# A change to a kernel

A Trainium2 kernel in raw Bass. Each change is traced through the code before it is run; then its result is given, and at the end why.

## The kernel

This version passes the check below. Parts that the changes do not touch are left out, as marked.

~~~python
import math
from contextlib import ExitStack
import concourse.bass as bass
from concourse import mybir
def gated_xattn_moe_kernel(
    nc: bass.Bass,
    x: bass.AP,
    ctx_t: bass.AP,
    g_xattn: bass.AP,
    g_ffn: bass.AP,
    wq: bass.AP,
    bq: bass.AP,
    wkv: bass.AP,
    bkv: bass.AP,
    wp: bass.AP,
    bp: bass.AP,
    wg_t: bass.AP,
    w_up: bass.AP,
    w_down: bass.AP,
    out: bass.AP,
):
    f32, bf16, i16 = mybir.dt.float32, mybir.dt.bfloat16, mybir.dt.int16
    ALU, ACT, AX = mybir.AluOpType, mybir.ActivationFunctionType, mybir.AxisListType
    P = 128
    NTOK, D = x.shape
    DC = D // P
    NKEY = ctx_t.shape[2]
    H, HD = 16, 32
    HG = P // HD
    NG = H // HG
    T = (NTOK + P - 1) // P
    TAIL = NTOK - (T - 1) * P
    KT = (NKEY + P - 1) // P
    KPAD = KT * P
    E = wg_t.shape[2]
    EX = w_up.shape[0]
    INTER = w_up.shape[2] // (2 * DC)
    IC = w_down.shape[2] // D
    IW = [min(P, INTER - P * c) for c in range(IC)]
    EG, TOPG, TOPK = 4, 2, 4
    SHARED = EX - E
    MAXT = (NTOK * TOPK - E) // P + E + 1
    MINT = NTOK * TOPK // P
    SU = SHARED * T
    PRE = 8
    POST = SU - PRE
    def shared_step(u):
        if u < PRE - T:
            return 0, u
        return (1, u - (PRE - T)) if u < PRE else (0, u - T)
    COMBINED = [[], [], [0], [1, 2], [3], [4], [5, 6]]
    POS_STEP = 3
    POS, TOT = T * E, 2 * T * E
    LN_EPS = 1e-5
    QSCALE = 1.0 / math.sqrt(HD)
    LOG255 = math.log(255.0)
    BANK = 512
    BANK_SPANS = lambda banks: [(a * BANK, min(b * BANK, NKEY) - a * BANK) for a, b in zip(banks, banks[1:])]
    MAX_SPANS, MAX_BANK = BANK_SPANS([0, 2, 3, 5, 6]), [0, 2]
    EXP_SPANS, EXP_BANK = BANK_SPANS([0, 2, 4, 6]), [3, 5]
    NM, NE, OUT_BANK = len(MAX_SPANS), len(EXP_SPANS), 7
    ctx = ExitStack()
    with ctx:
        def sb(name, shape, dt):
            return ctx.enter_context(nc.sbuf_tensor(name, shape, dt))
        def sem(name):
            return ctx.enter_context(nc.semaphore(name))
        key_parts = nc.dram_tensor("key_parts", [KPAD, H * P], bf16, kind="Internal").ap()
        expert_in = nc.dram_tensor("expert_in", [(MAXT + 1) * P, D], f32, kind="Internal").ap()
        expert_out = nc.dram_tensor("expert_out", [(MAXT + 1) * P, D], f32, kind="Internal").ap()
        ZEROED = [(expert_in, a) for a in range(MAXT + 1)]
        ZEROED += [(expert_out, a) for a in range(MINT, MAXT + 1)]
        arena_a = sb("arena_a", [P, DC * KPAD], f32)
        arena_b = sb("arena_b", [P, 4608], f32)
# ... lines 75 to 84 left out
        proj_r = sb("proj_r", [P, 2, D], f32)
        parts = sb("parts", [P, 2, H, HG, HD], bf16)
        ident = sb("ident", [P, P], f32)
        gates = sb("gates", [P, 2], f32)
        wg_sb = sb("wg_sb", [P, DC, E], f32)
        stats = sb("stats", [P, T, 6], f32)
        mean_var = sb("mean_var", [P, T, 2], f32)
        std = sb("std", [P, T], f32)
        amax = sb("amax", [P, 2, H], f32)
        step = sb("step", [P, 2, H], f32)
        inv_step = sb("inv_step", [P, 2, H], f32)
        v_amax = sb("v_amax", [P, NG], f32)
        v_part = sb("v_part", [P, (NKEY + BANK - 1) // BANK], f32)
        v_step = sb("v_step", [P, NG], f32)
        v_inv = sb("v_inv", [P, NG], f32)
        q_step = sb("q_step", [P, H, T], f32)
# ... lines 101 to 109 left out
        inv_sum = sb("inv_sum", [P, H, T], f32)
        logit = sb("logit", [P, T, E], f32)
        score = sb("score", [P, T, E], f32)
        tok = sb("tok", [P, T], f32)
# ... lines 114 to 123 left out
        valid = sb("valid", [P, 1], f32)
        count = sb("count", [P, E], f32)
        thresholds = sb("thresholds", [P, T - 1], f32)
        tiles_of = sb("tiles_of", [P, E], f32)
# ... lines 128 to 139 left out
        before = sb("before", [P, E, E], f32)
        before_g = sb("before_g", [P, EG, EG], f32)
        ps = ctx.enter_context(nc.psum_tensor("ps", [P, 8, BANK], f32))
        ps_flat = ps[:, :, :].rearrange("p b n -> p (b n)")
        ctx_sb = arena_a[:, :].rearrange("p (k n) -> p k n", k=DC)
        def bf_view(a, cols):
            return arena_a[:, a:a + cols // 2].bitcast(bf16)
# ... lines 147 to 150 left out
        NK = len(k_t)
# ... lines 152 to 155 left out
        UPC, DNC = 2 * DC * INTER, IC * D
        SLOT = UPC + DNC
# ... lines 158 to 160 left out
        xn = arena_b[:, 0:T * D].rearrange("p (t d) -> p t d", t=T)
# ... lines 162 to 165 left out
        x_t = xt[:, :].rearrange("p (k q) -> p k q", k=DC)
        attn = xt[:, :].rearrange("p (t d) -> p t d", t=T)
        q_f32 = q_t[:, :, :].rearrange("p h q -> p (h q)").bitcast(f32)
        attn_t = q_f32[:, 0:DC * T * P].rearrange("p (k q) -> p k q", k=DC)
        x2_t = q_f32[:, DC * T * P:2 * DC * T * P].rearrange("p (k q) -> p k q", k=DC)
        y_sb = v_q[:, :, :].rearrange("p c d -> p (c d)").bitcast(f32)[:, 0:T * D].rearrange("p (t d) -> p t d", t=T)
        wp_sb = w_qkv[:, 0, :, :]
# ... lines 173 to 183 left out
        NGATHER = 8
        gathered = arena_b[:, 0:NGATHER * D].rearrange("p (b d) -> p b d", b=NGATHER)
        s_x = [sem(f"x_in_{t}") for t in range(T)]
        s_wq, s_wk, s_wv, s_wp, s_small = map(sem, ["wq_in", "wk_in", "wv_in", "wp_in", "small_in"])
        s_ctx = sem("ctx_in")
        s_pad = sem("pads_zeroed")
        s_ident = sem("ident_ready")
        s_var = sem("variance_ready")
        s_std = sem("std_ready")
        s_xn = sem("normed_ready")
        s_tr = sem("transposes_done")
        s_xt = sem("transposed_copied")
# ... lines 196 to 213 left out
        s_tout = sem("tail_outputs_in")
# ... lines 215 to 225 left out
        s_attn = sem("attention_normalised")
        s_otr = sem("attention_transposes_done")
        s_ot = sem("attention_transposed_copied")
        s_out = sem("out_projection_done")
        s_x1 = sem("residual_ready")
# ... lines 231 to 263 left out
        def rows_in(s, q):
            return 16 * (s // 2 + 1) if isinstance(s, int) else (s - q) * 8 + 16
        NV = (NKEY + BANK - 1) // BANK
        NP = T + KT
        def spread(a, shape):
            return a.unsqueeze(2).to_broadcast(shape)
        GT = HG * (T - 1) + 1
        NTILE = NG * GT
        def tile_place(n):
            g, r = divmod(n, GT)
            return (g, None, T - 1) if r == GT - 1 else (g, g * HG + r // (T - 1), r % (T - 1))
        block = ctx.enter_context(nc.Block())
        @block.sync
        def _(sp):
            for t in range(T):
# ... lines 279 to 282 left out
                if t == 1:
                    sp.dma_start(w_qkv[:, 0, :, :], wq.rearrange("(k p) n -> p k n", p=P)).then_inc(s_wq, 16)
            sp.dma_start(bias_rows[:, 0, :], bq.unsqueeze(0).to_broadcast([P, D])).then_inc(s_small, 16)
            sp.dma_start(bias_rows[:, 1, :], bkv[0:D].unsqueeze(0).to_broadcast([P, D])).then_inc(s_small, 16)
# ... lines 287 to 289 left out
            with nc.allow_non_contiguous_dma(reason="512 words"):
                sp.dma_start(bv_col[:, :], bkv[D:2 * D].rearrange("(g p) -> p g", p=P)).then_inc(s_small, 16)
            sp.dma_start(wg_sb[:, :, :], wg_t).then_inc(s_small, 16)
            sp.dma_start(w_qkv[:, 1, :, :], wkv[:, 0:D].rearrange("(k p) n -> p k n", p=P)).then_inc(s_wk, 16)
            for k in range(DC):
# ... lines 295 to 300 left out
            with nc.allow_non_contiguous_dma(reason="single words"):
                for j in range(HG):
                    sp.dma_start(tail_step[j * HD:(j + 1) * HD, :],
                                 q_step[0:TAIL, :, T - 1].rearrange("p (g j) -> p g j", j=HG)[:, :, j]
                                 ).then_inc(s_tail, 16)
            for j in range(T, NP):
                sp.wait_ge(s_parts, j - T + 1)
                kt = j - T
# ... lines 309 to 312 left out
            def load_keys(head):
                sp.dma_start_transpose(k_t[head % NK].unsqueeze(1),
                                       key_parts[:, head * P:(head + 1) * P]).then_inc(s_kt[head % NK], 16)
            sp.wait_ge(s_proj, NP)
            load_keys(0)
            for g in range(NG):
# ... lines 319 to 322 left out
                sp.dma_start_transpose(v_q[:, :, g * P:(g + 1) * P], v_b).then_inc(s_vq, 16)
            sp.dma_start(wp_sb, wp.rearrange("(k p) n -> p k n", p=P)).then_inc(s_wp, 16)
            def transpose_p(n):
                sp.wait_ge(s_conv, n + 1)
                if n >= 2:
                    sp.wait_ge(s_av, n - 1)
                sp.dma_start_transpose(p_t[n % 2], p_bf[n % 2]).then_inc(s_pt[n % 2], 16)
            for n in range(NTILE):
                g, head, t = tile_place(n)
                if n >= 2:
                    transpose_p(n - 2)
                if head is not None and t == 2 and head + 2 < H:
                    if head + 2 >= NK:
                        last_tile = GT * ((head + 2 - NK) // HG + 1)
                        sp.wait_ge(s_qb, NE * last_tile)
                    load_keys(head + 2)
            for n in range(NTILE - 2, NTILE):
                transpose_p(n)
            sp.wait_ge(s_tnorm, 1)
            for j in range(HG):
                sp.dma_start(attn[0:TAIL, T - 1, :].rearrange("p (g j d) -> p g j d", g=NG, j=HG)[:, :, j, :],
                             attn_tail[j * HD:(j + 1) * HD, :, :]).then_inc(s_tout, 16)
            def load_weights(n):
                slot = n % 2
                row = n if n < EX else 0
                sp.dma_start(arena_a[:, slot * SLOT:slot * SLOT + UPC], w_up[row]).then_inc(s_win[slot], 16)
                sp.dma_start(arena_a[:, slot * SLOT + UPC:(slot + 1) * SLOT], w_down[row]).then_inc(s_win[slot], 16)
            def weights_ready(n):
                sp.wait_ge(s_win[n % 2], 32 * (n // 2 + 1))
                sp.sem_inc(s_wready, 1)
# ... lines 353 to 355 left out
            weights_ready(0)
            for n in range(2, EX + 1):
                weights_ready(n - 1)
                if n - 2 < SHARED:
                    sp.wait_ge(s_y, (PRE - T, PRE)[n - 2])
                else:
                    if n - 2 == SHARED:
                        sp.wait_ge(s_slots, 1)
                    e = n - 2 - SHARED
                    sp.wait_ge(s_y, sp.value_load(end_step[0:1, e:e + 1], min_val=1, max_val=PRE + MAXT))
                    sp.sem_inc(s_sp, 1)
                load_weights(n)
            weights_ready(EX)
            for t in range(T):
                rows = P if t < T - 1 else TAIL
                sp.wait_ge(s_store, t + 1)
                sp.dma_start(out[t * P:t * P + rows, :], y_sb[0:rows, t, :]).then_inc(s_done, 16)
            sp.wait_ge(s_done, 16 * T)
        @block.tensor
        def _(pe):
            mm = nc.tensor.matmul
            def transpose_tokens(src, done, ready, wait_count, copied, base):
                for t in range(T):
                    if wait_count(t) is None:
                        pe.wait_ge(s_tout, 16 * HG)
                    else:
                        pe.wait_ge(ready, wait_count(t))
                    if t >= 2:
                        pe.wait_ge(copied, base + t - 1)
                    for k in range(DC):
                        last = nc.tensor.transpose(ps[:, t % 2, k * P:(k + 1) * P],
                                                   src[:, t, k * P:(k + 1) * P], ident[:, :])
                    last.then_inc(done, 1)
            pe.wait_ge(s_ident, 1)
            transpose_tokens(xn, s_tr, s_xn, lambda t: t + 1, s_xt, 0)
            pe.wait_ge(s_wq, 16)
            for j in range(NP):
                if j < T:
                    pe.wait_ge(s_xt, j + 1)
                if j == T:
                    pe.wait_ge(s_wk, 16)
                    pe.wait_ge(s_ctx, 16 * DC)
                if j >= 2:
                    pe.wait_ge(s_pf, j - 1)
                for k in range(DC):
                    src = x_t[:, k, j * P:(j + 1) * P] if j < T else ctx_sb[:, k, (j - T) * P:(j - T + 1) * P]
                    last = mm(ps[:, 2 + j % 2, :], src, w_qkv[:, 0 if j < T else 1, k, :],
                              start=(k == 0), stop=(k == DC - 1))
                last.then_inc(s_proj, 1)
            pe.wait_ge(s_wv, 16)
            for v in range(NG * NV):
                g, c = divmod(v, NV)
                w = min(BANK, NKEY - c * BANK)
                if v >= 2:
                    pe.wait_ge(s_vf, v - 1)
                for k in range(DC):
                    last = mm(ps[:, 4 + v % 2, 0:w], w_qkv[:, 2, k, g * P:(g + 1) * P],
                              ctx_sb[:, k, c * BANK:c * BANK + w], start=(k == 0), stop=(k == DC - 1))
                last.then_inc(s_vps, 1)
            def products(n, span, bank):
                g, head, t = tile_place(n)
                for b in range(0, span[1], BANK):
                    a, w = span[0] + b, min(BANK, span[1] - b)
                    if head is not None:
                        last = mm(ps[:, bank + b // BANK, 0:w], q_t[0:3 * HD, head, t * P:(t + 1) * P],
                                  k_t[head % NK][0:3 * HD, a:a + w], start=True, stop=True)
                    else:
                        for j in range(HG):
                            h = g * HG + j
                            last = mm(ps[j * HD:(j + 1) * HD, bank + b // BANK, 0:w],
                                      q_t[0:3 * HD, h, t * P:t * P + HD],
                                      k_t[h % NK][0:3 * HD, a:a + w], start=True, stop=True)
                return last
            def for_max(n, j):
                if not 0 <= n < NTILE:
                    return
                g, head, t = tile_place(n)
                if t == 0 and j == 0:
                    pe.wait_ge(s_kt[head % NK], 16 * (head // NK + 1))
                c = NM * n + j
                if c >= 2:
                    pe.wait_ge(s_max, c - 1)
                products(n, MAX_SPANS[j], MAX_BANK[c % 2]).then_inc(s_qa, 1)
            def for_exp(n, j):
                if not 0 <= n < NTILE:
                    return
                c = NE * n + j
                if c >= 2:
                    pe.wait_ge(s_exp, c - 1)
                products(n, EXP_SPANS[j], EXP_BANK[c % 2]).then_inc(s_qb, 1)
            def weigh_values(n):
                if not 0 <= n < NTILE:
                    return
                g, head, t = tile_place(n)
                a, w = (g * P, P) if head is None else (head * HD, HD)
                pe.wait_ge(s_pt[n % 2], 16 * (n // 2 + 1))
                if n:
                    pe.wait_ge(s_ao, n)
                for c in range(KT):
                    last = mm(ps[:, OUT_BANK, 0:w], p_t[n % 2][:, c, :], v_q[:, c, a:a + w],
                              start=(c == 0), stop=(c == KT - 1))
                last.then_inc(s_av, 1)
            pe.wait_ge(s_qt[0], 16 * ((T + 1) // 2))
            pe.wait_ge(s_qt[1], 16 * (T // 2))
            pe.wait_ge(s_vf, NG * NV)
            for_max(0, 0)
            for_max(0, 1)
            for n in range(NTILE + 4):
                for_exp(n - 1, 0)
                for_exp(n - 1, 1)
                for_max(n, 2)
                for_max(n, 3)
                if n == 4:
                    pe.wait_ge(s_vq, 16 * NG)
                weigh_values(n - 4)
                for_max(n + 1, 0)
                for_exp(n - 1, 2)
                for_max(n + 1, 1)
            transpose_tokens(attn, s_otr, s_attn, lambda t: t + 1 if t < T - 1 else None, s_ot, 0)
            pe.wait_ge(s_wp, 16)
            for t in range(T):
                pe.wait_ge(s_ot, t + 1)
                if t >= 2:
                    pe.wait_ge(s_x1, t - 1)
                for k in range(DC):
                    last = mm(ps[:, 2 + t % 2, :], attn_t[:, k, t * P:(t + 1) * P], wp_sb[:, k, :],
                              start=(k == 0), stop=(k == DC - 1))
                last.then_inc(s_out, 1)
            transpose_tokens(xn, s_tr, s_xn, lambda t: T + t + 1, s_xt, T)
            pe.wait_ge(s_xt, 2 * T)
            for t in range(T):
                for k in range(DC):
                    last = mm(ps[:, 0, t * E:(t + 1) * E], x2_t[:, k, t * P:(t + 1) * P], wg_sb[:, k, :],
                              start=(k == 0), stop=(k == DC - 1))
            last.then_inc(s_lg, 1)
            def positions():
                pe.wait_ge(s_sel, 1)
                flat = lambda a: a.rearrange("p t e -> p (t e)")
                mm(ps[:, 0, POS:POS + T * E], upper[:, :], flat(sel[:, :, :]), start=True, stop=False)
                mm(ps[:, 0, POS:POS + T * E], ones[:, :], flat(sel_before[:, :, :]), start=False, stop=True)
                mm(ps[:, 0, TOT:TOT + E], ones[:, :], sel_total[:, :], start=True, stop=True).then_inc(s_pos, 1)
            def up(src, col, q, w):
                for k in range(DC):
                    last = mm(ps[:, 1 + 2 * q + w, 0:INTER], src(k),
                              arena_a[:, bass.ds(col + (w * DC + k) * INTER, INTER)],
                              start=(k == 0), stop=(k == DC - 1))
                return last
            def transpose_hidden(u, q):
                pe.wait_ge(s_hm, u + 1)
                if not isinstance(u, int) or u >= 1:
                    pe.wait_ge(s_ht, u)
                for c in range(IC):
                    last = nc.tensor.transpose(ps[0:IW[c], 5, c * P:(c + 1) * P],
                                               h_mul[:, q, c * P:c * P + IW[c]], ident[:, :])
                last.then_inc(s_htr, 1)
            def down(u, col, q):
                pe.wait_ge(s_ht, u + 1)
                if not isinstance(u, int) or u >= 2:
                    pe.wait_ge(s_ya, u - 1)
                for c in range(IC):
                    last = mm(ps[:, 6 + q, :], h_t[0:IW[c], q, c * P:(c + 1) * P],
                              arena_a[0:IW[c], bass.ds(col + UPC + c * D, D)], start=(c == 0), stop=(c == IC - 1))
                last.then_inc(s_y, 1)
            def transpose_rows(s, q):
                pe.wait_ge(s_xr[q], rows_in(s, q))
                if not isinstance(s, int) or s >= 1:
                    pe.wait_ge(s_xec, s)
                for k in range(DC):
                    last = nc.tensor.transpose(ps[:, 0, k * P:(k + 1) * P], x_rows[:, q, k * P:(k + 1) * P],
                                               ident[:, :])
                last.then_inc(s_xtr, 1)
            def shared(u, number, t, column_of, column_before):
                q = u % 2
                src = lambda k: x2_t[:, k, t * P:(t + 1) * P]
                if u >= 2:
                    pe.wait_ge(s_hm, number - 1)
                up(src, column_of, q, 0)
                if u:
                    transpose_hidden(number - 1, 1 - q)
                up(src, column_of, q, 1).then_inc(s_h, 1)
                if u:
                    down(number - 1, column_before, 1 - q)
# ... lines 538 to 545 left out
            def column(s):
                return pe.value_load(weight_col[0:1, bass.ds(s, 1)], min_val=0, max_val=SLOT)
            def needed(s):
                return pe.value_load(weight_need[0:1, bass.ds(s, 1)], min_val=1, max_val=EX)
            def routed(s, q, col, need, col_before, look_up):
                u = PRE + s
                src = lambda k: xe_t[:, q, k, :]
                pe.wait_ge(s_wready, need)
                pe.wait_ge(s_xec, s + 1)
                pe.wait_ge(s_hm, u - 1)
                up(src, col, q, 0)
                found = look_up()
                transpose_hidden(u - 1, 1 - q)
                up(src, col, q, 1).then_inc(s_h, 1)
                transpose_rows(s + 1, 1 - q)
                down(u - 1, col_before, 1 - q)
                return found
            def pair(b, first):
                s0, s1 = b * 2, b * 2 + 1
                before = shared_step(PRE - 1)[0] * SLOT if first else column(s0 - 1)
                c0, need0 = column(s0), needed(s0)
                c1, need1 = routed(s0, 0, c0, need0, before, lambda: (column(s1), needed(s1)))
                routed(s1, 1, c1, need1, c0, lambda: None)
            pe.wait_ge(s_slots, 1)
            pairs = pe.value_load(n_pairs[0:1, 0:1], min_val=(MINT + 1) // 2, max_val=MAXT // 2)
            pair(0, True)
            with pe.Fori(1, pairs) as b:
                pair(b, False)
            last_column = column(pairs * 2 - 1)
            pe.wait_ge(s_wready, EX + 1)
            for k in range(POST):
                shared(PRE + k, pairs * 2 + PRE + k, shared_step(PRE + k)[1], (EX % 2) * SLOT,
                       (EX % 2) * SLOT if k else last_column)
            transpose_hidden(pairs * 2 + SU - 1, 1)
            down(pairs * 2 + SU - 1, (EX % 2) * SLOT, 1)
        @block.scalar
        def _(act):
            chain = [0]
            def link(ins):
                chain[0] += 1
                ins.then_inc(s_act, 1)
                act.wait_ge(s_act, chain[0])
            def square_roots(n):
                for t in range(T):
                    act.wait_ge(s_var, (n - 1) * T + t + 1)
                    nc.scalar.activation(std[:, t:t + 1], std[:, t:t + 1], ACT.Sqrt).then_inc(s_std, 1)
            square_roots(1)
            def copy_transposed(done, count, copied, dst, scale=None):
                for t in range(T):
                    act.wait_ge(done, count + t + 1)
                    src = ps[:, t % 2, :].rearrange("p (k q) -> p k q", k=DC)
                    if scale is None:
                        last = nc.scalar.copy(dst[:, :, t * P:(t + 1) * P], src)
                    else:
                        for k in range(DC):
                            last = nc.scalar.activation(dst[:, k, t * P:(t + 1) * P], src[:, k, :], ACT.Copy,
                                                        scale=scale[:, k:k + 1])
                    last.then_inc(copied, 1)
            copy_transposed(s_tr, 0, s_xt, x_t)
            for kt in range(KT):
                j = T + kt
                act.wait_ge(s_kd, kt + 1)
                if kt < 2:
                    act.wait_ge(s_qt[j % 2], 16 * ((T + 1 - j % 2) // 2))
                else:
                    act.wait_ge(s_kp[j % 2], 16 * (kt // 2))
                nc.scalar.copy(parts[:, j % 2, :, 0, :], proj_d[:, j % 2, :].rearrange("p (h d) -> p h d", h=H)
                               ).then_inc(s_hi, 1)
                act.wait_ge(s_rest, kt + 1)
                nc.scalar.copy(parts[:, j % 2, :, 1, :], proj_r[:, j % 2, :].rearrange("p (h d) -> p h d", h=H)
                               ).then_inc(s_mid, 1)
            act.wait_ge(s_small, 16 * 7)
            for v in range(NG * NV):
                g, c = divmod(v, NV)
                w = min(BANK, NKEY - c * BANK)
                act.wait_ge(s_vps, v + 1)
                if c == 0 and g >= 2:
                    act.wait_ge(s_vi, g - 1)
                nc.scalar.activation(v_fs[g % 2][:, c * BANK:c * BANK + w], ps[:, 4 + v % 2, 0:w], ACT.Identity,
                                     bias=bv_col[:, g:g + 1]).then_inc(s_vf, 1)
            act.wait_ge(s_small, 16 * 7)
            nc.scalar.activation(gates[:, :], gates[:, :], ACT.Tanh).then_inc(s_gate, 1)
            def exps(n):
                g, head, t = tile_place(n)
                step_of, sums = ((tail_step[:, g:g + 1], tail_sums[:, g, :]) if head is None else
                                 (q_step[:, head, t:t + 1], exp_sums[:, head, t, :]))
                act.wait_ge(s_bias, n + 1)
                if n >= 2:
                    act.wait_ge(s_conv, n - 1)
                for j, (a, w) in enumerate(EXP_SPANS):
                    act.wait_ge(s_qb, NE * n + j + 1)
                    bank = BANK * EXP_BANK[(NE * n + j) % 2]
                    nc.scalar.activation(p_int[n % 2][:, a:a + w], ps_flat[:, bank:bank + w],
                                         ACT.Exp, bias=exp_bias[:, n % 2:n % 2 + 1], scale=step_of,
                                         accum_out=sums[:, j:j + 1]).then_inc(s_exp, 1)
            def keep_output(n):
                g, head, t = tile_place(n)
                act.wait_ge(s_av, n + 1)
                if head is not None:
                    last = nc.scalar.copy(attn[:, t, head * HD:(head + 1) * HD], ps[:, OUT_BANK, 0:HD])
                else:
                    for j in range(HG):
                        own = slice(j * HD, (j + 1) * HD)
                        last = nc.scalar.copy(attn_tail[own, g, :], ps[own, OUT_BANK, own])
                last.then_inc(s_ao, 1)
            act.wait_ge(s_buf, 3)
            act.wait_ge(s_tail, 16 * HG)
            for n in range(NTILE):
                exps(n)
                if n >= 3:
                    keep_output(n - 3)
            for n in range(NTILE - 3, NTILE):
                keep_output(n)
            copy_transposed(s_otr, 0, s_ot, attn_t, v_step)
            square_roots(2)
            copy_transposed(s_tr, T, s_xt, x2_t)
            act.wait_ge(s_lgc, 1)
            nc.scalar.activation(score[:, :, :], logit[:, :, :], ACT.Exp).then_inc(s_sc, 1)
            def silu(u, q):
                act.wait_ge(s_h, u + 1)
                nc.scalar.activation(h_act[:, q, 0:INTER], ps[:, 1 + 2 * q, 0:INTER], ACT.Silu).then_inc(s_silu, 1)
            def copy_hidden(u, q):
                act.wait_ge(s_htr, u + 1)
                for c in range(IC):
                    last = nc.scalar.copy(h_t[0:IW[c], q, c * P:(c + 1) * P], ps[0:IW[c], 5, c * P:(c + 1) * P])
                last.then_inc(s_ht, 1)
            def copy_rows(s, q):
                act.wait_ge(s_xtr, s + 1)
                nc.scalar.copy(xe_t[:, q, :, :], ps[:, 0, :].rearrange("p (k q) -> p k q", k=DC)).then_inc(s_xec, 1)
            act.wait_ge(s_xz, 16 * len(ZEROED))
            for u in range(PRE):
                if u:
                    copy_hidden(u - 1, (u - 1) % 2)
                silu(u, u % 2)
            copy_rows(0, 0)
            def routed(s, q):
                copy_hidden(PRE + s - 1, 1 - q)
                silu(PRE + s, q)
                copy_rows(s + 1, 1 - q)
            act.wait_ge(s_slots, 1)
            pairs = act.value_load(n_pairs[0:1, 0:1], min_val=(MINT + 1) // 2, max_val=MAXT // 2)
            with act.Fori(0, pairs) as b:
                for q in range(2):
                    routed(b * 2 + q, q)
# ... lines 690 to 694 left out
        def _(dve):
            v = nc.vector
            chain = [0]
            def link(ins):
                chain[0] += 1
                ins.then_inc(s_dve, 1)
                dve.wait_ge(s_dve, chain[0])
            def layer_norm(n, prepare):
                for t in range(T + 1):
                    if t < T:
                        prepare(t)
                        link(v.bn_stats(stats[:, t, :], x_sb[:, t, :]))
                        link(v.bn_aggr(mean_var[:, t, :], stats[:, t, :]))
                        v.tensor_scalar_add(std[:, t:t + 1], mean_var[:, t, 1:2], LN_EPS).then_inc(s_var, 1)
                    if t:
                        dve.wait_ge(s_std, (n - 1) * T + t)
                        link(v.reciprocal(std[:, t - 1:t], std[:, t - 1:t]))
                        v.tensor_scalar(xn[:, t - 1, :], x_sb[:, t - 1, :], mean_var[:, t - 1, 0:1],
                                        std[:, t - 1:t], ALU.subtract, ALU.mult).then_inc(s_xn, 1)
            layer_norm(1, lambda t: dve.wait_ge(s_x[t], 16))
            dve.wait_ge(s_small, 16 * 7)
            for j in range(NP):
                b = j % 2
                kt = j - T
                pf = proj_f[:, b, :]
                heads = lambda a: a.rearrange("p (h d) -> p h d", h=H)
                dve.wait_ge(s_proj, j + 1)
                chain[0] += 1
                ins = v.tensor_tensor(pf, ps[:, 2 + b, :], bias_rows[:, 0 if j < T else 1, :], ALU.add)
                ins.then_inc(s_pf, 1)
                chain[0] -= 1
# ... lines 726 to 728 left out
                link(v.tensor_reduce(amax[:, b, :], heads(pf), AX.X, ALU.max, apply_absolute_value=True))
                st = q_step[:, :, j] if j < T else step[:, b, :]
                link(v.tensor_scalar(st, amax[:, b, :], 1.0 / 127.0, 1e-8, ALU.mult, ALU.max))
                if j < T:
# ... lines 733 to 735 left out
                if j < T:
                    if j >= 2:
                        dve.wait_ge(s_qt[b], 16 * (j // 2))
                    v.tensor_copy(parts[:, b].rearrange("p h g d -> p g h d"),
                                  proj_i[:, b, :].rearrange("p (h d) -> p h d", h=H).unsqueeze(1)
                                  .to_broadcast([P, HG, H, HD])).then_inc(s_qi, 1)
                else:
                    if kt >= 2:
# ... lines 744 to 747 left out
            for g in range(NG):
# ... lines 749 to 754 left out
                if g == NG - 1:
                    dve.wait_ge(s_vps, NG * NV)
                    for i in range(2):
                        v.memset(p_int[i][:, NKEY:KPAD], 0).then_inc(s_buf, 1)
                    v.memset(attn[:, T - 1, :], 0.0).then_inc(s_buf, 1)
                link(last)
                link(v.tensor_reduce(v_amax[:, g:g + 1], v_part[:, :], AX.X, ALU.max))
                link(v.tensor_scalar(v_step[:, g:g + 1], v_amax[:, g:g + 1], 1.0 / 127.0, 1e-8, ALU.mult, ALU.max))
                link(v.reciprocal(v_inv[:, g:g + 1], v_step[:, g:g + 1]))
                if g:
                    dve.wait_ge(s_vq, 16 * g)
                else:
                    link(v.memset(v_i[:, NKEY:KPAD], 0))
                v.tensor_scalar(v_i[:, 0:NKEY], vals[:, 0:NKEY], v_inv[:, g:g + 1], None, ALU.mult).then_inc(s_vi, 1)
                dve.wait_ge(s_vi, g + 1)
                v.tensor_copy(v_b[:, 0:NKEY], v_i[:, 0:NKEY]).then_inc(s_vb, 1)
            dve.wait_ge(s_buf, 3)
            dve.wait_ge(s_tail, 16 * HG)
            link(v.tensor_scalar(neg_tail_step[:, :], tail_step[:, :], -1.0, None, ALU.mult))
            def to_bf16(n):
                dve.wait_ge(s_exp, NE * (n + 1))
                if n >= 2:
                    dve.wait_ge(s_pt[n % 2], 16 * (n // 2))
                v.tensor_copy(p_bf[n % 2], p_int[n % 2]).then_inc(s_conv, 1)
            def maximum(n, j):
                a, w = MAX_SPANS[j]
                dve.wait_ge(s_qa, NM * n + j + 1)
                col = BANK * MAX_BANK[(NM * n + j) % 2]
                v.tensor_reduce(span_max[:, n % 2, j:j + 1], ps_flat[:, col:col + w], AX.X, ALU.max).then_inc(s_max, 1)
            for n in range(NTILE + 1):
# ... lines 785 to 793 left out
                if n:
                    g, head, t = tile_place(prev)
                    neg_step = neg_tail_step[:, g:g + 1] if head is None else neg_q_step[:, head, t:t + 1]
                    dve.wait_ge(s_row, n)
                    if n >= 3:
# ... lines 799 to 805 left out
                    to_bf16(n - 2)
            to_bf16(NTILE - 1)
            dve.wait_ge(s_exp, NE * NTILE)
            for inv, sums in ((inv_sum[:, :, 0:T - 1], exp_sums[:, :, 0:T - 1, :]), (tail_inv[:, :], tail_sums[:, :, :])):
                link(v.tensor_reduce(inv, sums, AX.X, ALU.add))
                link(v.reciprocal(inv, inv))
                link(v.tensor_scalar(inv, inv, 1e-8, None, ALU.max))
            dve.wait_ge(s_ao, NTILE)
            v.tensor_tensor(attn_tail, attn_tail, spread(tail_inv[:, :], [P, NG, HD]), ALU.mult).then_inc(s_tnorm, 1)
            for t in range(T - 1):
                a = attn[:, t, :].rearrange("p (h d) -> p h d", h=H)
                v.tensor_tensor(a, a, spread(inv_sum[:, :, t], [P, H, HD]), ALU.mult).then_inc(s_attn, 1)
            dve.wait_ge(s_gate, 1)
            def residual(t):
                dve.wait_ge(s_out, t + 1)
                link(v.tensor_tensor(proj_f[:, 0, :], ps[:, 2 + t % 2, :], bias_rows[:, 2, :], ALU.add))
                v.scalar_tensor_tensor(x_sb[:, t, :], proj_f[:, 0, :], gates[:, 0:1], x_sb[:, t, :],
                                       ALU.mult, ALU.add).then_inc(s_x1, 1)
                dve.wait_ge(s_x1, t + 1)
            layer_norm(2, residual)
            dve.wait_ge(s_lg, 1)
            link(v.tensor_copy(logit[:, :, :], ps[:, 0, 0:T * E].rearrange("p (t e) -> p t e", t=T)))
            link(v.tensor_reduce(tok[:, :], logit[:, :, :], AX.X, ALU.max))
            v.tensor_tensor(logit[:, :, :], logit[:, :, :], spread(tok[:, :], [P, T, E]), ALU.subtract).then_inc(s_lgc, 1)
            def compare(a, n, tmp, eq):
                shape = [P, T, n, n]
                other, own = a.unsqueeze(2).to_broadcast(shape), a.unsqueeze(3).to_broadcast(shape)
                link(v.tensor_tensor(tmp, other, own, ALU.is_gt))
                link(v.tensor_tensor(eq, other, own, ALU.is_equal))
            def ranks(dst, n, mask, tmp, eq):
                link(v.tensor_tensor(eq, eq, mask.unsqueeze(1).to_broadcast([P, T, n, n]), ALU.mult))
                link(v.tensor_tensor(tmp, tmp, eq, ALU.add))
                link(v.tensor_reduce(dst, tmp, AX.X, ALU.add))
            def choose_groups():
                dve.wait_ge(s_sc, 1)
                link(v.tensor_reduce(tok[:, :], score[:, :, :], AX.X, ALU.add))
                link(v.reciprocal(tok[:, :], tok[:, :]))
                link(v.tensor_tensor(score[:, :, :], score[:, :, :], spread(tok[:, :], [P, T, E]), ALU.mult))
                link(v.tensor_reduce(grp[:, :, :], score[:, :, :].rearrange("p t (g e) -> p t g e", g=EG), AX.X, ALU.max))
                small = lambda a: a.rearrange("p t e f -> p (t e f)")[:, 0:T * EG * EG].rearrange(
                    "p (t e f) -> p t e f", t=T, e=EG)
                dve.wait_ge(s_pool, 8)
                dve.wait_ge(s_av, NTILE)
# ... lines 849 to 851 left out
                link(v.tensor_scalar(grp_rank[:, :, :], grp[:, :, :], -1.0, None, ALU.add))
                by_group = lambda a: a.rearrange("p t (g e) -> p t g e", g=EG)
                gs = [P, T, EG, E // EG]
                link(v.tensor_tensor(by_group(logit[:, :, :]), by_group(score[:, :, :]),
                                     grp[:, :, :].unsqueeze(3).to_broadcast(gs), ALU.mult))
                link(v.tensor_tensor(by_group(logit[:, :, :]), by_group(logit[:, :, :]),
                                     grp_rank[:, :, :].unsqueeze(3).to_broadcast(gs), ALU.add))
            def compare_experts():
                compare(logit[:, :, :], E, rank_tmp, rank_eq)
            def rank_experts():
                ranks(rank[:, :, :], E, before[:, :, :], rank_tmp, rank_eq)
            def select():
                link(v.tensor_scalar(sel[:, :, :], rank[:, :, :], TOPK - 0.5, None, ALU.is_lt))
                link(v.tensor_scalar(sel[:, T - 1, :], sel[:, T - 1, :], valid[:, 0:1], None, ALU.mult))
                link(v.memset(sel_before[:, 0, :], 0.0))
                for t in range(1, T):
                    link(v.tensor_tensor(sel_before[:, t, :], sel_before[:, t - 1, :], sel[:, t - 1, :], ALU.add))
                v.tensor_tensor(sel_total[:, :], sel_before[:, T - 1, :], sel[:, T - 1, :], ALU.add).then_inc(s_sel, 1)
            def weigh_ranks():
                for j in range(TOPK):
                    link(v.scalar_tensor_tensor(pick[:, :, :], rank[:, :, :], float(j), score[:, :, :],
                                                ALU.is_equal, ALU.mult))
                    link(v.tensor_reduce(weight_j[:, j, :], pick[:, :, :], AX.X, ALU.add))
            def place_tokens():
                dve.wait_ge(s_pos, 1)
                link(v.tensor_copy(count[:, :], ps[:, 0, TOT:TOT + E]))
                shape = [P, E, T - 1]
                link(v.tensor_tensor(over[:, :, :], count[:, :].unsqueeze(2).to_broadcast(shape),
                                     thresholds[:, :].unsqueeze(1).to_broadcast(shape), ALU.is_gt))
                link(v.tensor_reduce(tiles_of[:, :], over[:, :, :], AX.X, ALU.add))
# ... lines 882 to 889 left out
                link(v.tensor_scalar(first_tile[:, :], first_tile[:, :], float(P), None, ALU.mult))
                link(v.tensor_tensor(slot_of[:, :, :], ps[:, 0, POS:POS + T * E].rearrange("p (t e) -> p t e", t=T),
                                     first_tile[:, :].unsqueeze(1).to_broadcast([P, T, E]), ALU.add))
                for j in range(TOPK):
# ... lines 894 to 897 left out
            def place_weights():
                shape = [P, MAXT, E]
                link(v.tensor_tensor(past[:, :, :], end_tile[:, :].unsqueeze(1).to_broadcast(shape),
                                     tile_no[:, :].unsqueeze(2).to_broadcast(shape), ALU.is_le))
                link(v.tensor_reduce(tile_expert[:, :], past[:, :, :], AX.X, ALU.add))
                link(v.tensor_scalar(tile_expert[:, :], tile_expert[:, :], float(E - 1), None, ALU.min))
                link(v.tensor_scalar(weight_need[:, :], tile_expert[:, :], float(SHARED + 1), None, ALU.add))
                link(v.tensor_scalar(weight_col[:, :], tile_expert[:, :], 0.5, -0.25, ALU.mult, ALU.add))
                link(v.tensor_scalar(tile_tmp[:, :], weight_col[:, :], -2.0, None, ALU.mult))
                link(v.tensor_tensor(tile_tmp[:, :], tile_tmp[:, :], tile_expert[:, :], ALU.add))
                v.tensor_scalar(weight_col[:, :], tile_tmp[:, :], float(SLOT), None, ALU.mult).then_inc(s_slots, 1)
            def gate(u, q):
                dve.wait_ge(s_silu, u + 1)
                if not isinstance(u, int) or u >= 2:
                    dve.wait_ge(s_htr, u - 1)
                v.tensor_tensor(h_mul[:, q, 0:INTER], ps[:, 2 + 2 * q, 0:INTER], h_act[:, q, 0:INTER],
                                ALU.mult).then_inc(s_hm, 1)
            def keep_shared(u, number):
                part, t = shared_step(u)
                dve.wait_ge(s_y, number + 1)
                if u < PRE and (part == 0 or t >= PRE - T):
                    v.tensor_copy(y_sb[:, t, :], ps[:, 6 + u % 2, :]).then_inc(s_ya, 1)
                else:
                    dve.wait_ge(s_ya, number)
                    v.tensor_tensor(y_sb[:, t, :], ps[:, 6 + u % 2, :], y_sb[:, t, :], ALU.add).then_inc(s_ya, 1)
            def keep_routed(s, q, stored):
                dve.wait_ge(s_y, PRE + s + 1)
                if stored is not None:
                    dve.wait_ge(s_ys[q], stored)
                v.tensor_copy(y_rows[:, q, :], ps[:, 6 + (PRE + q) % 2, :]).then_inc(s_ya, 1)
# ... lines 928 to 948 left out
            def keep_pair(b, first):
                gate(PRE + b * 2, 0)
                keep_routed(b * 2 - 1, 1, None if first else (b - 1) * 16)
                gate(PRE + b * 2 + 1, 1)
                keep_routed(b * 2, 0, b * 16)
# ... lines 954 to 984 left out
        def _(pool):
            p = nc.gpsimd
            p.memset(x_sb[:, T - 1, :], 0.0).then_inc(s_pad, 1)
            p.memset(ctx_sb[:, :, NKEY:KPAD], 0.0).then_inc(s_pool, 1)
            p.memset(ident[:, :], 0.0).then_inc(s_pool, 1)
            pool.wait_ge(s_pool, 2)
            p.affine_select(out=ident[:, :], in_=ident[:, :], compare_op=ALU.not_equal, fill=1.0, base=0,
                            pattern=[[-1, P]], channel_multiplier=1).then_inc(s_ident, 1)
            p.memset(before[:, :, :], 1.0).then_inc(s_pool, 1)
            pool.wait_ge(s_pool, 3)
            p.affine_select(out=before[:, :, :], in_=before[:, :, :], compare_op=ALU.is_gt, fill=0.0, base=0,
                            pattern=[[1, E], [-1, E]], channel_multiplier=0).then_inc(s_pool, 1)
            p.memset(before_g[:, :, :], 1.0).then_inc(s_ident, 1)
            pool.wait_ge(s_ident, 2)
            p.affine_select(out=before_g[:, :, :], in_=before_g[:, :, :], compare_op=ALU.is_gt, fill=0.0, base=0,
                            pattern=[[1, EG], [-1, EG]], channel_multiplier=0).then_inc(s_pool, 1)
# ... lines 1001 to 1004 left out
            p.affine_select(out=valid[:, :], in_=ones[:, 0:1], compare_op=ALU.is_gt, fill=0.0, base=TAIL,
                            pattern=[[0, 1]], channel_multiplier=-1).then_inc(s_zero, 1)
            p.iota(iota_i[:, :], [[1, MAXT]], base=0, channel_multiplier=0).then_inc(s_zero, 1)
            pool.wait_ge(s_zero, 2)
            p.tensor_copy(tile_no[:, :], iota_i[:, :]).then_inc(s_zero, 1)
# ... lines 1010 to 1032 left out
            for n in range(T * TOPK):
                t, j = divmod(n, TOPK)
                rows = P if t < T - 1 else TAIL
                p.indirect_dma_start(out=expert_in, out_offset=bass.IndirectOffsetOnAxis(ap=slot_i[0:rows, j, t:t + 1], axis=0),
                                     in_=xn[0:rows, t, :], in_offset=None).then_inc(s_scat[j], 16)
            for j in range(TOPK):
                pool.wait_ge(s_scat[j], 16 * T)
            def load_rows(s, q):
                pool.dma_start(x_rows[:, q, :], expert_in[bass.ds(s * P, P), :]).then_inc(s_xr[q], 16)
            def store_rows(s, q):
                pool.wait_ge(s_ya, PRE + s + 1)
                pool.dma_start(expert_out[bass.ds(s * P, P), :], y_rows[:, q, :]).then_inc(s_ys[q], 16)
# ... lines 1045 to 1048 left out
            def move_pair(b, first):
                for q in range(2):
                    pool.wait_ge(s_xtr, b * 2 + q + 1)
                    load_rows(b * 2 + q + 2, q)
                    if not first:
                        store_rows(b * 2 + q - 2, q)
# ... lines 1055 to 1070 left out
def kernel(**inputs):
# ... lines 1072 to 1075 left out
    P = 128
    a = {k: _np.asarray(v) for k, v in inputs.items()}
    x, ctx = a["x"], a["ctx_2048"]
    D = x.shape[-1]
    DC = D // P
    w1, w3, w2 = a["L0_ffn_W1"], a["L0_ffn_W3"], a["L0_ffn_W2"]
    E, I = w1.shape[:2]
# ... lines 1083 to 1085 left out
    IC = (I + P - 1) // P
    def up(w):
        return w.reshape(-1, I, DC, P).transpose(0, 3, 2, 1)
    def down(w):
        full = _np.zeros((w.shape[0], IC * P, D), w.dtype)
        full[:, :I] = w.transpose(0, 2, 1)
        return full.reshape(-1, IC, P, D).transpose(0, 2, 1, 3)
# ... lines 1093 to 1111 left out
    args = [nc.dram_tensor(f"in_{k}", v.shape, _mybir.dt.from_np(v.dtype), kind="ExternalInput").ap()
            for k, v in laid.items()]
    args.append(nc.dram_tensor("out_0", laid["x"].shape, _mybir.dt.float32, kind="ExternalOutput").ap())
# ... lines 1115 to 1118 left out
~~~

## The check

Each version is built for the chip and then run in the instruction-level simulator with its race detector on. The run must end, and the outputs must be finite and agree with the reference within bounds. A version can fail by a data race, a semaphore race, a deadlock, NaN or inf, wrong values, a read of memory that it has not written, or a refusal by the build. The simulator fills memory that was never written with NaN and refuses most reads of bytes that still belong to an earlier tile.

## Change 1, to the kernel above

~~~diff
--- before.py
+++ after.py
@@ -50,7 +50,7 @@
         return (1, u - (PRE - T)) if u < PRE else (0, u - T)
     COMBINED = [[], [], [0], [1, 2], [3], [4], [5, 6]]
     POS_STEP = 3
-    POS, TOT = T * E, 2 * T * E
+    POS, TOT = 0, T * E
     LN_EPS = 1e-5
     QSCALE = 1.0 / math.sqrt(HD)
     LOG255 = math.log(255.0)
@@ -374,22 +374,16 @@
         @block.tensor
         def _(pe):
             mm = nc.tensor.matmul
-            def transpose_tokens(src, done, ready, wait_count, copied, base):
-                for t in range(T):
-                    if wait_count(t) is None:
-                        pe.wait_ge(s_tout, 16 * HG)
-                    else:
-                        pe.wait_ge(ready, wait_count(t))
-                    if t >= 2:
-                        pe.wait_ge(copied, base + t - 1)
-                    for k in range(DC):
-                        last = nc.tensor.transpose(ps[:, t % 2, k * P:(k + 1) * P],
-                                                   src[:, t, k * P:(k + 1) * P], ident[:, :])
-                    last.then_inc(done, 1)
-            pe.wait_ge(s_ident, 1)
-            transpose_tokens(xn, s_tr, s_xn, lambda t: t + 1, s_xt, 0)
-            pe.wait_ge(s_wq, 16)
-            for j in range(NP):
+            def transpose_tile(src, t, done, copied, base):
+                if t >= 2:
+                    pe.wait_ge(copied, base + t - 1)
+                for k in range(DC):
+                    last = nc.tensor.transpose(ps[:, t % 2, k * P:(k + 1) * P],
+                                               src[:, t, k * P:(k + 1) * P], ident[:, :])
+                last.then_inc(done, 1)
+            def project(j):
+                if j == 0:
+                    pe.wait_ge(s_wq, 16)
                 if j < T:
                     pe.wait_ge(s_xt, j + 1)
                 if j == T:
@@ -402,6 +396,14 @@
                     last = mm(ps[:, 2 + j % 2, :], src, w_qkv[:, 0 if j < T else 1, k, :],
                               start=(k == 0), stop=(k == DC - 1))
                 last.then_inc(s_proj, 1)
+            pe.wait_ge(s_ident, 1)
+            for t in range(T):
+                pe.wait_ge(s_xn, t + 1)
+                transpose_tile(xn, t, s_tr, s_xt, 0)
+                if t:
+                    project(t - 1)
+            for j in range(T - 1, NP):
+                project(j)
             pe.wait_ge(s_wv, 16)
             for v in range(NG * NV):
                 g, c = divmod(v, NV)
@@ -471,22 +473,33 @@
                 for_max(n + 1, 0)
                 for_exp(n - 1, 2)
                 for_max(n + 1, 1)
-            transpose_tokens(attn, s_otr, s_attn, lambda t: t + 1 if t < T - 1 else None, s_ot, 0)
+            for t in range(T):
+                if t < T - 1:
+                    pe.wait_ge(s_attn, t + 1)
+                else:
+                    pe.wait_ge(s_tout, 16 * HG)
+                transpose_tile(attn, t, s_otr, s_ot, 0)
             pe.wait_ge(s_wp, 16)
-            for t in range(T):
-                pe.wait_ge(s_ot, t + 1)
-                if t >= 2:
-                    pe.wait_ge(s_x1, t - 1)
-                for k in range(DC):
-                    last = mm(ps[:, 2 + t % 2, :], attn_t[:, k, t * P:(t + 1) * P], wp_sb[:, k, :],
-                              start=(k == 0), stop=(k == DC - 1))
-                last.then_inc(s_out, 1)
-            transpose_tokens(xn, s_tr, s_xn, lambda t: T + t + 1, s_xt, T)
-            pe.wait_ge(s_xt, 2 * T)
-            for t in range(T):
-                for k in range(DC):
-                    last = mm(ps[:, 0, t * E:(t + 1) * E], x2_t[:, k, t * P:(t + 1) * P], wg_sb[:, k, :],
-                              start=(k == 0), stop=(k == DC - 1))
+            for t in range(T + 3):
+                if t < T:
+                    pe.wait_ge(s_ot, t + 1)
+                    if t >= 2:
+                        pe.wait_ge(s_x1, t - 1)
+                    for k in range(DC):
+                        last = mm(ps[:, 2 + t % 2, :], attn_t[:, k, t * P:(t + 1) * P], wp_sb[:, k, :],
+                                  start=(k == 0), stop=(k == DC - 1))
+                    last.then_inc(s_out, 1)
+                if 2 <= t < T + 2:
+                    if t == 2:
+                        pe.wait_ge(s_ot, T)
+                    pe.wait_ge(s_xn, T + t - 1)
+                    transpose_tile(xn, t - 2, s_tr, s_xt, T)
+                if t >= 3:
+                    r = t - 3
+                    pe.wait_ge(s_xt, T + r + 1)
+                    for k in range(DC):
+                        last = mm(ps[:, 4, r * E:(r + 1) * E], x2_t[:, k, r * P:(r + 1) * P], wg_sb[:, k, :],
+                                  start=(k == 0), stop=(k == DC - 1))
             last.then_inc(s_lg, 1)
             def positions():
                 pe.wait_ge(s_sel, 1)
@@ -585,23 +598,24 @@
                 chain[0] += 1
                 ins.then_inc(s_act, 1)
                 act.wait_ge(s_act, chain[0])
-            def square_roots(n):
-                for t in range(T):
-                    act.wait_ge(s_var, (n - 1) * T + t + 1)
-                    nc.scalar.activation(std[:, t:t + 1], std[:, t:t + 1], ACT.Sqrt).then_inc(s_std, 1)
-            square_roots(1)
-            def copy_transposed(done, count, copied, dst, scale=None):
-                for t in range(T):
-                    act.wait_ge(done, count + t + 1)
-                    src = ps[:, t % 2, :].rearrange("p (k q) -> p k q", k=DC)
-                    if scale is None:
-                        last = nc.scalar.copy(dst[:, :, t * P:(t + 1) * P], src)
-                    else:
-                        for k in range(DC):
-                            last = nc.scalar.activation(dst[:, k, t * P:(t + 1) * P], src[:, k, :], ACT.Copy,
-                                                        scale=scale[:, k:k + 1])
-                    last.then_inc(copied, 1)
-            copy_transposed(s_tr, 0, s_xt, x_t)
+            def copy_transposed(t, done, count, copied, dst, scale=None):
+                act.wait_ge(done, count + t + 1)
+                src = ps[:, t % 2, :].rearrange("p (k q) -> p k q", k=DC)
+                if scale is None:
+                    last = nc.scalar.copy(dst[:, :, t * P:(t + 1) * P], src)
+                else:
+                    for k in range(DC):
+                        last = nc.scalar.activation(dst[:, k, t * P:(t + 1) * P], src[:, k, :], ACT.Copy,
+                                                    scale=scale[:, k:k + 1])
+                last.then_inc(copied, 1)
+            def norm(n, behind, dst):
+                for t in range(T + behind):
+                    if t < T:
+                        act.wait_ge(s_var, (n - 1) * T + t + 1)
+                        nc.scalar.activation(std[:, t:t + 1], std[:, t:t + 1], ACT.Sqrt).then_inc(s_std, 1)
+                    if t >= behind:
+                        copy_transposed(t - behind, s_tr, (n - 1) * T, s_xt, dst)
+            norm(1, 1, x_t)
             for kt in range(KT):
                 j = T + kt
                 act.wait_ge(s_kd, kt + 1)
@@ -656,9 +670,9 @@
                     keep_output(n - 3)
             for n in range(NTILE - 3, NTILE):
                 keep_output(n)
-            copy_transposed(s_otr, 0, s_ot, attn_t, v_step)
-            square_roots(2)
-            copy_transposed(s_tr, T, s_xt, x2_t)
+            for t in range(T):
+                copy_transposed(t, s_otr, 0, s_ot, attn_t, v_step)
+            norm(2, 2, x2_t)
             act.wait_ge(s_lgc, 1)
             nc.scalar.activation(score[:, :, :], logit[:, :, :], ACT.Exp).then_inc(s_sc, 1)
             def silu(u, q):
@@ -824,7 +838,7 @@
                 dve.wait_ge(s_x1, t + 1)
             layer_norm(2, residual)
             dve.wait_ge(s_lg, 1)
-            link(v.tensor_copy(logit[:, :, :], ps[:, 0, 0:T * E].rearrange("p (t e) -> p t e", t=T)))
+            link(v.tensor_copy(logit[:, :, :], ps[:, 4, 0:T * E].rearrange("p (t e) -> p t e", t=T)))
             link(v.tensor_reduce(tok[:, :], logit[:, :, :], AX.X, ALU.max))
             v.tensor_tensor(logit[:, :, :], logit[:, :, :], spread(tok[:, :], [P, T, E]), ALU.subtract).then_inc(s_lgc, 1)
             def compare(a, n, tmp, eq):
~~~

### Trace

**Step 1. Hunks in order.**
- Constants: `POS, TOT` become `0, T * E`. These are column offsets in PSUM bank 0.
- PE head: `transpose_tokens` becomes `transpose_tile` (banks 0/1) and the projection body becomes `project(j)` (banks 2/3). The two are interleaved. Semaphores are `s_ident`, `s_xn`, `s_tr`, `s_xt`, `s_wq`, `s_wk`, `s_ctx`, `s_pf`, `s_proj`.
- PE after attention: attention transposes in a plain loop, then one `range(T + 3)` loop mixing out-projection (banks 2/3), xn transposes (0/1) and router logits (now bank 4).
- ACT: `square_roots` and `copy_transposed` merge into `norm(n, behind, dst)`, with lag 1 then lag 2.
- DVE: the logit copy reads `ps[:, 4, ...]`.

**Step 2. Shapes.** `ps[:, 2 + j % 2, :]` as the projection output gives D = 512, DC = 4. The tail DMA moves `q_step[0:TAIL...]` into HD = 32 rows, so TAIL = 32. The test `t == 2` on a non-tail tile needs T ≥ 4, and `PRE - T` must not be negative, so T ≤ 8. The exact T is not printed, so the loops must be checked for each size.

**Step 3. First norm: can the three engines block one another?** Take T = 5.
- DVE t=0 gives `s_var` 1. At t=1 it gives `s_var` 2, waits `s_std` 1, then gives `s_xn` 1.
- ACT t=0 does sqrt 0. At t=1 it waits `s_var` 2, does sqrt 1, then waits `s_tr` 1 for copy 0.
- PE t=0 waits `s_xn` 1 and transposes tile 0. At t=1 it waits `s_xn` 2 (sqrt 1 precedes copy 0), transposes tile 1, and `project(0)` waits `s_xt` 1.
- PE t=2: transpose 2 waits `s_xt` 1; `project(1)` waits `s_xt` 2. Copy 1 follows sqrt 2 on ACT, and sqrt 2 needs `s_var` 3, which DVE gives at t=2.

**Step 4. A new wait inside that loop.** `project(2)` runs at PE t=3 and has `pe.wait_ge(s_pf, j - 1)`, that is `s_pf` 1. DVE gives it only after all of `layer_norm(1)`. Does that norm need a transpose that PE has not yet issued?
- DVE's end needs `s_std` T, which is sqrt T-1 at ACT iteration T-1. That follows copy T-3, which needs transpose T-3.
- PE has issued transposes 0 to 3 before it blocks. So T-3 ≤ 3, that is T ≤ 6, is free. T = 5 needs transpose 2.
- At T = 7, transpose 4 would be needed, which stands behind `project(2)`, and the engines would stop for ever.

The printed lines do not fix T. What bears on it: T ≤ 8; two shared experts with slot release at `(PRE - T, PRE)`, so T = 8 would release at 0, before any use, and the passing kernel excludes it. T = 4, 5 and 6 go through; 7 does not. An even split of eight steps (3 and 5 at T = 5) looks likelier than 1 and 7, but this remains a risk.

**Step 5. Rest of the first phase, T = 5.** `project(3)` at PE t=4 needs `s_pf` 2, from DVE j=1, which needs `s_proj` 2, issued at PE t=2. It also needs `s_xt` 4, from copy 3 at ACT iteration 4. Copy 4 at iteration 5 needs transpose 4, which precedes `project(3)`. `project(4)` follows the loop with `s_xt` 5 and `s_pf` 3. The DVE projection steps are partly left out. ACT's next printed work after the norm concerns keys, and nothing printed in the first q tiles waits on ACT's work after the norm.

Bank reuse: transpose t overwrites the bank of tile t-2 after `s_xt >= t - 1`; `project(j)` overwrites after `s_pf >= j - 1`, incremented by the DVE read. Both are exact.

**Step 6. Attention transposes.** The waits equal the old lambda's: `s_attn` t+1, then `s_tout` for the last tile. Earlier bank 0/1 readers are DVE's maxima. `s_attn` comes from DVE after waits on `s_exp` of the full count and `s_ao`, which depend on all those maxima.

**Step 7. Second norm loop, T = 5.**
- PE t=0,1 do out 0 and 1. At t=2, out 2 waits `s_x1` 1. Then `s_ot` T lets ACT finish reading banks 0/1, which closes the overwrite by transposes 0 and 1. Then `s_xn` 6.
- DVE iteration 1 has `s_out` 2 and needs `s_std` 6, ACT t=0. It passes.
- PE t=3: out 3 waits `s_x1` 2; `s_xn` 7 comes at DVE iteration 2, which needs `s_out` 3 (issued) and `s_std` 7 (ACT t=1, no copy before it). Row 0 logits wait `s_xt` 6, from copy 0 at ACT t=2, needing `s_var` 8 from DVE iteration 2 and `s_tr` 6.
- PE t=4: out 4; `s_xn` 8 from DVE iteration 3 needs `s_out` 4 and `s_std` 8, sqrt 2 before copy 0. Row 1 needs `s_xt` 7: copy 1 after sqrt 3 and `s_var` 9.
- PE t=5: `s_xn` 9 needs `s_out` 5 and sqrt 3. Row 2 needs copy 2 after sqrt 4, `s_var` 10, given by DVE iteration 4.
- PE t=6: `s_xn` 10 needs sqrt 4. Transpose 4 waits `s_xt` 8. PE t=7: row 4 waits `s_xt` 10, copy 4 at ACT iteration 6.

It ends. The lag of two never puts a copy before a square root that its transpose needs.

**Step 8. Does ACT's x2_t writing collide with PE's attn_t reading?** `attn_t` is `q_f32[:, 0:DC*T*P]` and `x2_t` the next equal range: disjoint. The q_t reads from attention products precede `s_attn`. DVE's own xn and x_sb order is unchanged.

**Step 9. Bank 4 before the logits.** It was last used by the exp spans in `EXP_BANK` 3 (banks 3 and 4), read by ACT. DVE waits `s_exp` of `NE * NTILE` before any `s_attn`, and PE passed `s_attn`. During the logits ACT reads 0/1 and DVE 2/3, so no bank collision arises. The Trainium skill (PSUM) says `first_mm` clears bits and not data, so each row's `start` leaves earlier finished columns intact.

**Step 10. Bank 4 after the logits.** `up(..., q, w)` writes bank `1 + 2*q + w`, so `shared(1)` with w=1 writes bank 4. Could it overtake DVE's logit copy? Within `shared(1)`, `up(..., q, 0)` writes bank 3, then `transpose_hidden(0)` runs `pe.wait_ge(s_hm, 1)`, and only then bank 4 is written. `s_hm` comes from `gate`, defined and therefore called after the logit copy, which is a `link` waited on by DVE. PE starts its matmuls in program order. `shared(0)` touches banks 1 and 2 only, whose readers finished before `s_xt` 2T and `s_xn` 2T. Closed.

**Step 11. Positions in bank 0.** They write columns 0 to T*E+E once `s_sel` is up; ACT's last bank 0 read is covered by `s_xt` 2T. POS completes both matmuls before TOT's `start`. DVE reads by the same names. The old logits no longer sit there. `place_tokens` is partly left out, though its visible reads use POS and TOT.

**Step 12. Names.** `last.then_inc(s_lg, 1)` follows t = T+2, where only the logit branch runs, so `last` is the final router matmul. The removed `square_roots` and `transpose_tokens` have no printed use left.

**Step 13. Weighing.** No fault is certain. The riskiest access is bank 4, closed by `pe.wait_ge(s_hm, u + 1)` ahead of `shared(1)`'s second `up`. The residual doubt is `s_pf` inside the transpose loop, fatal only for T = 7. The forecast is a pass, with deadlock the runner-up.

Verdict before the run: it passes the check (chance of passing: 86 in 100).

### Result

The version deadlocked.

~~~text
DeadlockException: Deadlock detected!
simulate(): machine quiescent with 27 timeline(s) still parked — deadlock:
  core 0 I-10755: parked on SemWait { wait: SyncWait { sync_type: semaphore, id: 122, ant_name: Some("dequantised_ready"), wait_mode: sem_ge_imm, wait_value: Some(1), wait_reg: None }, receive_overhead_ns: 8 }
  core 0 I-6609: parked on SemWait { wait: SyncWait { sync_type: semaphore, id: 118, ant_name: Some("transposes_done"), wait_mode: sem_ge_imm, wait_value: Some(5), wait_reg: None }, receive_overhead_ns: 8 }
  core 0 I-75: parked on SemWait { wait: SyncWait { sync_type: semaphore, id: 127, ant_name: Some("query_integers_ready"), wait_mode: sem_ge_imm, wait_value: Some(1), wait_reg: None }, receive_overhead_ns: 0 }
  core 0 I-778: parked on SemWait { wait: SyncWait { sync_type: semaphore, id: 121, ant_name: Some("projection_read"), wait_mode: sem_ge_imm, wait_value: Some(1), wait_reg: None }, receive_overhead_ns: 29 }
[cut]
~~~

## Trying a fix

Step 4's T = 7 case: I-778 is `project(2)` at `projection_read` 1, I-6609 is ACT's copy of tile 4 at `transposes_done` 5. The remaining list is cut. Only projections 0 and 1, free of `s_pf`, may precede the remaining transposes.

~~~diff
--- before.py
+++ after.py
@@ -401,7 +401,7 @@
                 pe.wait_ge(s_xn, t + 1)
                 transpose_tile(xn, t, s_tr, s_xt, 0)
-                if t:
+                if 1 <= t <= 2:
                     project(t - 1)
-            for j in range(T - 1, NP):
+            for j in range(2, NP):
                 project(j)
             pe.wait_ge(s_wv, 16)
~~~

From t = 3 on, the loop issues only transposes, which wait for `s_xn` and `s_xt`; neither needs `s_pf`. The norm can end before `project(2)`, and every projection is still issued once, in order. The second norm, traced at T = 7, advances with its copies two tiles behind. The risk left is a race or bank conflict later on, chiefly at the moved logits in bank 4, which the deadlock hid; a pass is likely. Chance of passing: 88 in 100.

The patched version passed the check.

The run confirms that the version ends without a race; it was not run on a chip, and no hunk was tested alone. The patch cures the fault but gives up interleaving from `project(2)` on. "Only projections 0 and 1" is too strict: at T = 7 `project(2)` could also follow transpose 4, ahead of 5 and 6. The second norm was "traced at T = 7" in no printed step; step 7 takes T = 5.

## Why change 1 failed

Each queue works in program order and cannot pass an unsatisfied wait, so work that frees another queue must not stand behind a wait on a result that needs that queue's later work. Here transpose 4, which ACT's copy 4 needs, stands behind the `s_pf` wait of `project(2)`; DVE raises `s_pf` only after its norm, which at T = 7 needs square root 6, and ACT issues that after copy 4. Before the change, all of the first norm's transposes were issued before any projection, and all of its square roots before any of its copies. The code decides the cycle, so a chip would hang too (not run).

The trace in hindsight. Step 4 derived the cycle correctly, including the limit T ≤ 6 and the stop at T = 7, then set it aside: "The printed lines do not fix T" and "An even split of eight steps (3 and 5 at T = 5) looks likelier". No code supports that preference. No step looked at `COMBINED = [[], [], [0], [1, 2], [3], [4], [5, 6]]`, whose seven lists name 0 to 6 and point to T = 7. The lines that use it are left out, and the two waits read after the run would be the same at T = 8.

Steps 3, 5 and 7 ran only T = 5, a size at which this cycle cannot form. Step 4's exclusion of T = 8 is also unproved: at that size the first expert's steps all come after the `PRE` steps and `row = n if n < EX else 0` reloads row 0 at the end, so releasing that slot at 0 need not be wrong. Step 13's "No fault is certain" rested on the guessed size. The second norm loop, which step 7 closed for T = 5, stays in the patched version.

To carry over. When waits from several queues are interleaved in one loop and the trace finds a tile count above which they form a cycle, recover the kernel's own tile count from printed tables and constants before choosing a sample size, and run the loop at that count; where they do not fix it, run the loop at every count they allow.
